# A change to a kernel

A Trainium2 kernel in raw Bass. Each change is traced through the code before it is run; then its result is given, and at the end why.

## The inputs

From the reference program:

~~~python
kernel_name = 'mk_hybrid_d2_jaxref_r8_ca6d5e'
~~~

The reference program's inputs, by name, type and shape:

~~~text
L0_attn_a_X: float32 [16, 256, 128]
L0_attn_a_W_q: float32 [128, 256]
L0_attn_a_W_k: float32 [128, 256]
L0_attn_a_W_v: float32 [128, 256]
L0_attn_a_W_o: float32 [256, 128]
L0_attn_a_lambda_q1: float32 [8, 16]
L0_attn_a_lambda_k1: float32 [8, 16]
L0_attn_a_lambda_q2: float32 [8, 16]
L0_attn_a_lambda_k2: float32 [8, 16]
L0_attn_a_rms_scale: float32 [32]
L0_attn_b_Wq: float32 [128, 128]
L0_attn_b_Wk: float32 [128, 128]
L0_attn_b_Wv: float32 [128, 128]
L0_attn_b_Wo: float32 [128, 128]
L0_ffn_gate_w: float32 [128, 8]
L0_ffn_gate_b: float32 [8]
L0_ffn_sh_w1: float32 [128, 512]
L0_ffn_sh_b1: float32 [512]
L0_ffn_sh_w2: float32 [512, 128]
L0_ffn_sh_b2: float32 [128]
L0_ffn_ew1: float32 [8, 128, 512]
L0_ffn_eb1: float32 [8, 512]
L0_ffn_ew2: float32 [8, 512, 128]
L0_ffn_eb2: float32 [8, 128]
L1_attn_a_Wq: float32 [128, 128]
L1_attn_a_bq: float32 [128]
L1_attn_a_Wk: float32 [128, 128]
L1_attn_a_bk: float32 [128]
L1_attn_a_Wv: float32 [128, 128]
L1_attn_a_bv: float32 [128]
L1_attn_b_gamma1: float32 [128]
L1_attn_b_W_in: float32 [384, 128]
L1_attn_b_conv_w: float32 [192, 1, 4]
L1_attn_b_conv_b: float32 [192]
L1_attn_b_W_gates: float32 [384, 192]
L1_attn_b_b_gates: float32 [384]
L1_attn_b_forget_base: float32 [192]
L1_attn_b_W_out: float32 [128, 192]
L1_attn_b_gamma2: float32 [128]
L1_attn_b_W_grow: float32 [512, 128]
L1_attn_b_W_shrink: float32 [128, 256]
L1_ffn_norm1_w: float32 [128]
L1_ffn_norm2_w: float32 [128]
L1_ffn_wq: float32 [128, 128]
L1_ffn_wk: float32 [128, 128]
L1_ffn_wv: float32 [128, 128]
L1_ffn_wo: float32 [128, 128]
L1_ffn_router_w: float32 [128, 8]
L1_ffn_sh_gate: float32 [128, 256]
L1_ffn_sh_up: float32 [128, 256]
L1_ffn_sh_down: float32 [256, 128]
L1_ffn_e_gate: float32 [8, 128, 256]
L1_ffn_e_up: float32 [8, 128, 256]
L1_ffn_e_down: float32 [8, 256, 128]
~~~

## The kernel

This version passes the check below. Parts that the changes do not touch are left out, as marked.

~~~python
from contextlib import ExitStack
import concourse.bass as bass
from concourse import mybir
F32 = mybir.dt.float32
F32R = mybir.dt.float32r
BF16 = mybir.dt.bfloat16
ALU = mybir.AluOpType
ACT = mybir.ActivationFunctionType
AX = mybir.AxisListType.X
P = 128
D = 128
SEQ = 256
NSEQ = 16
TPS = SEQ // P
# ... lines 15 to 21 left out
BIG = 1e30
class Chain:
    def __init__(self, eng, sem, base):
        self.eng, self.sem, self.base, self.n = eng, sem, base, 0
# ... lines 26 to 32 left out
    def sb(self, name, shape, dt=F32):
        return self.ctx.enter_context(self.nc.sbuf_tensor(name, shape, dt))
    def bank(self, name, banks=1):
        return self.ctx.enter_context(self.nc.psum_tensor(name, [P, 512 * banks], F32))
    def sem(self, name):
        s = self.nc.alloc_semaphore(name)
        self.sems.append(s)
        return s
# ... lines 41 to 45 left out
    st = Stage(nc)
# ... lines 47 to 73 left out
    X, ident, WH, WL = G["X"], G["ident"], G["WH"], G["WL"]
# ... lines 75 to 84 left out
    st = Stage(nc)
    sb, sem = (lambda n, s, d=F32: st.sb(f"{tag}_{n}", s, d)), (lambda n: st.sem(f"{tag}_{n}"))
# ... lines 87 to 89 left out
    mv = sb("mv", [P, TPB, 2])
    rs = sb("rs", [P, TPB])
    rs2 = sb("rs2", [P, TPB])
    xn = sb("xn", [P, TPB, D])
# ... lines 94 to 111 left out
    credit = sb("credit", [P, 16])
# ... lines 113 to 127 left out
    misc = st.bank(f"{tag}_misc")
# ... lines 129 to 202 left out
            def spread(b, e):
                act.wait_ge(wb_psum, b * E + e)
                act.wait_ge(out_free, b * (E + 1) + e - 1 + 2)
                act.activation(wbc[:, e % 2, :], wbb[:, :], ACT.Identity).then_inc(wb_copied, 1)
# ... lines 207 to 243 left out
            def stat(b):
                ch = Chain(dve, prep_chain, b * NPREP)
                for t in range(TPB):
                    last = dve.bn_stats(stats[:, t, :], SB_[:, b + 1, t, :])
                ch(last)
                dve.memset(spare[:, :], 0.0)
                for t in range(TPB):
                    last = dve.bn_aggr(mv[:, t, :], stats[:, t, :])
                last.then_inc(mv_ready, 1)
            def norm(b):
                dve.wait_ge(rstd_ready, b + 1)
                for t in range(TPB):
                    if gelu:
                        last = dve.tensor_scalar(xn[:, t, :], SB_[:, b + 1, t, :], mv[:, t, 0:1], rs[:, t:t + 1], ALU.subtract, ALU.mult)
                    else:
                        last = dve.tensor_scalar(xn[:, t, :], SB_[:, b + 1, t, :], rs[:, t:t + 1], None, ALU.mult)
                last.then_inc(xn_ready, 1)
            def split_x(b, q):
                dve.wait_ge(xT32_ready, b + 1)
                dve.tensor_copy(xh[q][:, :], xT[:, :]).then_inc(xhigh_ready, 1)
                dve.wait_ge(xhigh_ready, b + 1)
                dve.tensor_tensor(xl[q][:, :], xT[:, :], xh[q][:, :].bitcast(F32), ALU.subtract).then_inc(xT_ready, 1)
# ... lines 266 to 314 left out
            def spread(b, e):
                dve.wait_ge(wb_psum, b * E + e)
                dve.wait_ge(out_free, b * (E + 1) + e - 1 + 2)
                dve.tensor_copy(wbc[:, e % 2, :], wbb[:, :]).then_inc(wb_copied, 1)
# ... lines 319 to 435 left out
            def spread(b, e, q):
                pe.wait_ge(wb_copied, b * E + e)
                pe.matmul(wbb[:, :], selE[:, e - 1, :], cTh[q][:, :], start=True, stop=False)
                pe.matmul(wbb[:, :], selE[:, e - 1, :], cTl[q][:, :], start=False, stop=True).then_inc(wb_psum, 1)
# ... lines 440 to 475 left out
def make_globals(nc, ctx):
    G = {}
    G["X"] = ctx.enter_context(nc.sbuf_tensor("X", [P, NT, D], F32))
    G["Y"] = ctx.enter_context(nc.sbuf_tensor("Y", [P, NT, D], F32))
    G["ident"] = ctx.enter_context(nc.sbuf_tensor("ident", [P, P], F32))
    return G
def weight_memory(nc, ctx, G, tag, width):
    G["WH"] = ctx.enter_context(nc.sbuf_tensor(f"{tag}_WH", [P, (E + 1) * width], F32R))
    G["WL"] = ctx.enter_context(nc.sbuf_tensor(f"{tag}_WL", [P, (E + 1) * width], F32R))
def init_globals(nc, G, x, y=None):
    st = Stage(nc)
    loaded, cleared = st.sem("init_loaded"), st.sem("init_cleared")
    X, Y, ident = G["X"], G["Y"], G["ident"]
# ... lines 489 to 508 left out
    st = Stage(nc)
# ... lines 510 to 537 left out
def attention_stage(nc, tag, kind, G, w):
    X, Y, ident = G["X"], G["Y"], G["ident"]
    diff, full, masked = kind == "diff", kind == "full", kind != "full"
    NMAP, QUAD, NQ = 16, 4, 4
    DH, DV = (16, 32) if diff else (8, 8)
    GR = 64 if diff else 32
    NTL = NMAP * GR // P
    HPT = P // GR
    QT = QUAD // HPT
    KR = 3 * DH + 2
    NV = NMAP // 2 if diff else NMAP
# ... lines 549 to 555 stand in the diff
    S0 = PAD // TPS
    st = Stage(nc)
    sb, sem = (lambda n, s, d=F32: st.sb(f"{tag}_{n}", s, d)), (lambda n: st.sem(f"{tag}_{n}"))
    spare = sb("spare", [P, 1])
    epst = sb("epst", [P, 4])
    stats, mv = sb("stats", [P, TPS, 6]), sb("mv", [P, TPS, 2])
    rs, rs2, rs3 = sb("rs", [P, TPS]), sb("rs2", [P, TPS]), sb("rs3", [P, TPS])
# ... lines 563 to 577 stand in the diff
    rec = sb("rec", [P, TPS, NMAP])
    ctx = sb("ctx", [P, TPS, VW])
    cT = sb("cT", [P, NC * SEQ])
    cTh, cTl = sb("cTh", [P, NC * SEQ], F32R), sb("cTl", [P, NC * SEQ], F32R)
    credit = sb("credit", [P, 16])
# ... lines 583 to 594 left out
    rows = sb("rows", [P, 3, HPT])
    rvec = sb("rvec", [P, 3])
    colc = sb("colc", [P, 3])
# ... lines 598 to 629 stand in the diff
        @block.sync
        def _(sp):
# ... lines 632 to 635 left out
            sp.dma_start(raw[:, 2 * n + VW:].rearrange("p (c d) -> p c d", d=D), w["wo"].rearrange("(c p) d -> p c d", p=P)).then_inc(w_in, 16)
            if diff:
                for k, name in enumerate(("lambda_q1", "lambda_q2", "lambda_k1", "lambda_k2")):
                    sp.dma_start(lamr[:, k, :], w[name].rearrange("h d -> (h d)").unsqueeze(0).to_broadcast([P, NV * DH])).then_inc(w_in, 16)
                for k in range(P // DV):
# ... lines 641 to 646 stand in the diff
            pool.memset(epst[:, :], 1e-5)
            pool.memset(half[:, :], -0.5)
            pool.memset(padm[:, :, :, :, :], 0.0)
            pool.memset(epsr[:, :], 1e-6)
            pool.memset(nil[:, :], 0.0)
            pool.memset(inv_dv[:, :], 1.0 / DV)
            pool.memset(eps_dv[:, :], 1e-5)
            pool.memset(rows[:, :, :], -1.0)
# ... lines 655 to 661 stand in the diff
                pool.affine_select(out=rows[:, k, :], in_=rows[:, k, :], compare_op=ALU.is_ge, fill=0.0, base=-a,
                                   pattern=[[-GR, HPT]], channel_multiplier=1).then_inc(c_pool, 1)
            pool.wait_ge(c_pool, 4)
            for k, (a, z) in enumerate(((DH, 2 * DH), (2 * DH, 3 * DH), (3 * DH, 3 * DH + 2))):
# ... lines 666 to 675 stand in the diff
                pool.tensor_tensor(lame[:, :], econst[:, :], lams[:, :], ALU.pow).then_inc(c_pool, 1)
            pool.wait_ge(started, 1)
            def root(b):
# ... lines 679 to 682 left out
                if full:
                    ch(last)
                    ch(pool.tensor_tensor(rs2[:, :], rs[:, :], rs[:, :], ALU.mult))
                    ch(pool.tensor_tensor(rs3[:, :], rs2[:, :], mv[:, :, 1], ALU.mult))
# ... lines 687 to 698 stand in the diff
                pool.wait_ge(ss_ready, k + 1)
                pool.tensor_tensor(sm[:, :], ss[:, :], inv_dv[:, :], ALU.mult).then_inc(ss_mean, 1)
                pool.wait_ge(ss_mean, k * 2 + 1)
                pool.tensor_tensor(sm2[:, :], sm[:, :], eps_dv[:, :], ALU.add).then_inc(ss_mean, 1)
# ... lines 703 to 719 stand in the diff
                pool.wait_ge(y_done, NSEQ + 1)
                pool.tensor_tensor(XS[:, NSEQ + S0 - 1, :, :], XS[:, NSEQ + S0 - 1, :, :], YS[:, NSEQ + S0 - 1, :, :], ALU.add)
        @block.scalar
        def _(act):
            act.wait_ge(started, 1)
            def turned(m):
                act.wait_ge(misc_full, m + 1)
                act.activation(xT[:, :], misc[:, 0:SEQ], ACT.Identity, scale=insc[:, :] if full else 1.0).then_inc(misc_read, 1)
            def high(m, k, nqk):
                act.wait_ge(misc_full, m + 1)
                if k % 2:
                    act.activation(hi2[:, :], misc[:, :], ACT.Identity, bias=colc[:, 2:3]).then_inc(qk_high, 1)
                else:
                    act.activation(hi2[:, :], misc[:, :], ACT.Identity).then_inc(qk_high, 1)
            def values(m, q):
# ... lines 735 to 751 stand in the diff
            turned(lead["T"])
            for k in range(NTL):
                high(lead[f"QK{k}"], k, k)
            values(lead["V"], 0)
            with act.Fori(0, NSEQ // 2) as i:
                for p in range(2):
                    b = i * 2 + p
# ... lines 759 to 765 stand in the diff
                            elif name == "ctxT":
                                ctx_turned(use(b, name))
                            elif name == "V":
# ... lines 769 to 785 stand in the diff
            dve.wait_ge(w_in, NWIN)
# ... lines 787 to 794 stand in the diff
            dve.wait_ge(w_step, 1)
# ... lines 796 to 822 left out
            dve.memset(credit[:, 13:14], 0.0).then_inc(started, 1)
            dve.wait_ge(started, 1)
            def stat(b):
                for t in range(TPS):
                    last = dve.bn_stats(stats[:, t, :], XS[:, b + S0, t, :])
                last.then_inc(stat_step, 1)
                dve.wait_ge(stat_step, b + 1)
                dve.memset(spare[:, :], 0.0)
# ... lines 831 to 875 stand in the diff
                if diff:
                    dve.wait_ge(rr_ready, k + 1)
                    dve.tensor_tensor(ctx[:, :, :].rearrange("p t (h d) -> p (t h) d", d=DV), Dd[:, :, :, :].rearrange("p t h d -> p (t h) d"),
                                      rr[:, :].unsqueeze(2).to_broadcast([P, TPS * NV, DV]), ALU.mult).then_inc(ctx_ready, 1)
            def split_ctx(k, m):
                dve.wait_ge(misc_read, m + 1)
# ... lines 882 to 931 stand in the diff
            def product(out, pairs):
                for k, (sh, sl, mh_, ml) in enumerate(pairs):
# ... lines 934 to 937 left out
            def free_bank(m):
                pe.wait_ge(misc_read, m)
# ... lines 940 to 945 left out
            def project(b, m, k):
# ... lines 947 to 952 left out
                last.then_inc(misc_full, 1)
            def values(b, m):
                free_bank(m)
                for t in range(TPS):
# ... lines 957 to 1008 stand in the diff
                for c in range(NC):
                    for t in range(TPS):
                        last = pe.transpose(misc[:, (c * TPS + t) * P:(c * TPS + t + 1) * P], ctx[:, t, c * P:(c + 1) * P], ident[:, :])
                last.then_inc(misc_full, 1)
            def project_out(k, m):
                free_bank(m)
                pe.wait_ge(cT_ready, k + 1)
                for t in range(TPS):
                    last = product(misc[:, t * D:(t + 1) * D],
# ... lines 1018 to 1040 stand in the diff
                            elif name == "y":
                                project_out(b, use(b, name))
                            elif name == "T":
                                turn(b + 1, use(b, name))
                            elif name == "V":
# ... lines 1046 to 1055 stand in the diff
def attn_args(kind, a):
    if kind == "diff":
# ... lines 1058 to 1062 left out
def single_head_stage(nc, tag, G, w):
    X, ident = G["X"], G["ident"]
    XS = X[:, :, :].rearrange("p (s t) d -> p s t d", t=TPS)
    S0 = PAD // TPS
    SCALE = float(D) ** -0.5
    st = Stage(nc)
    sb, sem = (lambda n, s, d=F32: st.sb(f"{tag}_{n}", s, d)), (lambda n: st.sem(f"{tag}_{n}"))
    spare = sb("spare", [P, 1])
    epst = sb("epst", [P, 4])
    stats, mv, rs, rs2 = sb("stats", [P, TPS, 6]), sb("mv", [P, TPS, 2]), sb("rs", [P, TPS]), sb("rs2", [P, TPS])
    half = sb("half", [P, TPS])
    xn, xT = sb("xn", [P, TPS, D]), sb("xT", [P, SEQ])
    wq, wk, wv = sb("wq", [D, D]), sb("wk", [D, D]), sb("wv", [D, D])
    bq, bk, bv = sb("bq", [D, 1]), sb("bk", [D, 1]), sb("bv", [P, D])
    QT, KT, V = [sb(f"QT{k}", [P, SEQ]) for k in range(2)], [sb(f"KT{k}", [P, SEQ]) for k in range(2)], [sb(f"V{k}", [P, TPS, D]) for k in range(2)]
    m, nm, rsum, rinv = sb("m", [P, TPS]), sb("nm", [P, TPS]), sb("rsum", [P, TPS]), sb("rinv", [P, TPS])
    Pm, PT = sb("Pm", [P, TPS, SEQ]), sb("PT", [P, TPS, SEQ])
# ... lines 1080 to 1082 left out
    s_psum, m_ready, nm_ready, p_ready, pT_psum, pT_ready, rinv_ready, o_psum, x_done = [sem(n) for n in ("s_psum", "m_ready", "nm_ready", "p_ready", "pT_psum", "pT_ready", "rinv_ready", "o_psum", "x_done")]
# ... lines 1084 to 1096 left out
            def root(b):
                pool.wait_ge(mv_ready, b + 1)
                pool.tensor_tensor(rs2[:, :], mv[:, :, 1], epst[:, 0:mv.shape[1]], ALU.add).then_inc(var_ready, 1)
                pool.wait_ge(var_ready, b + 1)
                pool.tensor_tensor(rs[:, :], rs2[:, :], half[:, :], ALU.pow).then_inc(rstd_ready, 1)
# ... lines 1102 to 1133 left out
            def norm(b):
                for t in range(TPS):
                    last = dve.bn_stats(stats[:, t, :], XS[:, b + S0, t, :])
                last.then_inc(stat_step, 1)
                dve.wait_ge(stat_step, b + 1)
                dve.memset(spare[:, :], 0.0)
                for t in range(TPS):
                    last = dve.bn_aggr(mv[:, t, :], stats[:, t, :])
                last.then_inc(mv_ready, 1)
# ... lines 1143 to 1216 left out
    X, Y, ident, GT, VT = G["X"], G["Y"], G["ident"], G["GT"], G["VT"]
# ... lines 1218 to 1221 left out
    st = Stage(nc)
    sb, sem = (lambda n, s, d=F32: st.sb(f"{tag}_{n}", s, d)), (lambda n: st.sem(f"{tag}_{n}"))
    spare, credit = sb("spare", [P, 1]), sb("credit", [P, 2])
    epst = sb("epst", [P, 4])
    stats, mv, half = sb("stats", [P, TPB, 6]), sb("mv", [P, TPB, 2]), sb("half", [P, TPB])
    rs, r2, r3, rq = [sb(n, [P, TPB]) for n in ("rs", "r2", "r3", "rq")]
    xn, xT = sb("xn", [P, TPB, D]), sb("xT", [P, BLK])
# ... lines 1229 to 1244 left out
            def root(b):
                pool.wait_ge(mv_ready, b + 1)
                ch = Chain(pool, pool_chain, b * 4)
                ch(pool.tensor_tensor(r2[:, :], mv[:, :, 1], epst[:, 0:mv.shape[1]], ALU.add))
                ch(pool.tensor_tensor(rs[:, :], r2[:, :], half[:, :], ALU.pow))
                ch(pool.tensor_tensor(r3[:, :], rs[:, :], rs[:, :], ALU.mult))
                ch(pool.tensor_tensor(r2[:, :], r3[:, :], mv[:, :, 1], ALU.mult))
                pool.tensor_tensor(rq[:, :], r2[:, :], half[:, :], ALU.pow).then_inc(rstd_ready, 1)
# ... lines 1253 to 1269 left out
            def stat(b):
                for t in range(TPB):
                    last = dve.bn_stats(stats[:, t, :], XB[:, b + 1, t, :])
                last.then_inc(stat_step, 1)
                dve.wait_ge(stat_step, b + 1)
                dve.memset(spare[:, :], 0.0)
                for t in range(TPB):
                    last = dve.bn_aggr(mv[:, t, :], stats[:, t, :])
                last.then_inc(mv_ready, 1)
# ... lines 1279 to 1323 left out
    st = Stage(nc)
    sb, sem = (lambda n, s, d=F32: st.sb(f"{tag}_{n}", s, d)), (lambda n: st.sem(f"{tag}_{n}"))
# ... lines 1326 to 1329 left out
    credit = sb("credit", [HC, 6])
# ... lines 1331 to 1443 left out
    X, Y, ident = G["X"], G["Y"], G["ident"]
    XB = X[:, :, :].rearrange("p (b t) d -> p b t d", t=TPB)
    YB = Y[:, :, :].rearrange("p (b t) d -> p b t d", t=TPB)
    st = Stage(nc)
    sb, sem = (lambda n, s, d=F32: st.sb(f"{tag}_{n}", s, d)), (lambda n: st.sem(f"{tag}_{n}"))
    spare, credit = sb("spare", [P, 1]), sb("credit", [P, 2])
    stats, mv, half = sb("stats", [P, TPB, 6]), sb("mv", [P, TPB, 2]), sb("half", [P, TPB])
    rs, r2, r3 = [sb(n, [P, TPB]) for n in ("rs", "r2", "r3")]
    xn, xT = sb("xn", [P, TPB, D]), sb("xT", [P, BLK])
# ... lines 1453 to 1457 left out
    xT_psum, xT_ready, u_psum, gate_ready, m_ready, o_psum, x_done = [sem(n) for n in ("xT_psum", "xT_ready", "u_psum", "gate_ready", "m_ready", "o_psum", "x_done")]
# ... lines 1459 to 1468 left out
            def root(b):
                pool.wait_ge(mv_ready, b + 1)
                ch = Chain(pool, pool_chain, b * 2)
                ch(pool.tensor_tensor(r2[:, :], mv[:, :, 0], mv[:, :, 0], ALU.mult))
                ch(pool.tensor_tensor(r3[:, :], r2[:, :], mv[:, :, 1], ALU.add))
                pool.tensor_tensor(rs[:, :], r3[:, :], half[:, :], ALU.pow).then_inc(rstd_ready, 1)
                pool.tensor_tensor(XB[:, b + 1, :, :], XB[:, b + 1, :, :], YB[:, b + 1, :, :], ALU.add).then_inc(x_added, 1)
# ... lines 1476 to 1490 left out
            def stat(b):
                for t in range(TPB):
                    last = dve.bn_stats(stats[:, t, :], YB[:, b + 1, t, :])
                last.then_inc(stat_step, 1)
                dve.wait_ge(stat_step, b + 1)
                dve.memset(spare[:, :], 0.0)
                for t in range(TPB):
                    last = dve.bn_aggr(mv[:, t, :], stats[:, t, :])
                last.then_inc(mv_ready, 1)
            def norm(b):
                dve.wait_ge(rstd_ready, b + 1)
                for t in range(TPB):
                    last = dve.tensor_scalar(xn[:, t, :], YB[:, b + 1, t, :], rs[:, t:t + 1], None, ALU.mult)
                last.then_inc(xn_ready, 1)
# ... lines 1505 to 1590 left out
~~~

## The check

Each version is built for the chip and then run in the instruction-level simulator with its race detector on. The run must end, and the outputs must be finite and agree with the reference within bounds. A version can fail by a data race, a semaphore race, a deadlock, NaN or inf, wrong values, a read of memory that it has not written, or a refusal by the build. The simulator fills memory that was never written with NaN and refuses most reads of bytes that still belong to an earlier tile.

## Change 1, to the kernel above

~~~diff
--- before.py
+++ after.py
@@ -549,7 +549,10 @@
     VW = NV * DV
     NC = VW // P
     OV = DV + 1
-    RO = 1 if diff else 2
+    VG = 64 if diff else 32
+    NS = 2 if diff else 1
+    PW = 384 if masked else 512
+    NKU = NTL // 2
     SCALE = float(DH) ** -0.5
     XS = X[:, :, :].rearrange("p (s t) d -> p s t d", t=TPS)
     YS = Y[:, :, :].rearrange("p (s t) d -> p s t d", t=TPS)
@@ -563,15 +566,16 @@
     half, epsr = sb("half", [P, 32]), sb("epsr", [P, TPS])
     nil, inv_dv, eps_dv = sb("nil", [P, TPS * QUAD]), sb("inv_dv", [P, 16]), sb("eps_dv", [P, 16])
     xn = sb("xn", [P, TPS, D])
-    xhat = sb("xhat", [P, 2, TPS, D]) if full else None
     xT, xh, xl = sb("xT", [P, SEQ]), sb("xh", [P, SEQ], F32R), sb("xl", [P, SEQ], F32R)
     hi2 = sb("hi2", [P, 512], F32R)
     Q1 = [sb(f"Q1_{k}", [P, NTL * SEQ], F32R) for k in range(2)]
-    KS = [sb(f"KS_{k}", [P, NTL * SEQ], F32R) for k in range(2)]
+    kst = [sb(f"kst{k}", [P, 512], F32R) for k in range(2)]
+    KB = [sb(f"KB_{k}", [P, HPT, NTL * SEQ], F32R) for k in range(2)]
     Q2 = [sb(f"Q2_{k}", [P, QT * SEQ], F32R) for k in range(2)]
-    V = [sb(f"V_{k}", [P, TPS, NV, OV]) for k in range(2)]
-    Pm = [sb(f"Pm{k}", [P, 512]) for k in range(4)]
-    mx = sb("mx", [P, TPS, QUAD])
+    V = [sb(f"V_{k}", [P, TPS, NV, VG]) for k in range(2)]
+    Pm = [sb(f"Pm{k}", [P, QUAD, PW]) for k in range(2)]
+    OT = sb("OT", [P, NS * SEQ])
+    mx = [sb(f"mx{k}", [P, TPS, QUAD]) for k in range(2)]
     mh = sb("mh", [P, TPS, QUAD], F32R)
     padm = sb("padm", [P, QT, TPS, HPT, GR])
     O = sb("O", [P, TPS, NMAP, OV])
@@ -598,32 +602,37 @@
     insc = sb("insc", [P, 1])
     outsc = sb("outsc", [P, 1])
     if masked:
-        mf = sb("mf", [P, 2, 512])
-        identb, maskS, maskT = sb("identb", [P, P], BF16), sb("maskS", [P, 512], BF16), sb("maskT", [P, 512], BF16)
+        mf = Pm[0][:, :, :].rearrange("p j k -> p (j k)")[:, 0:5 * P].rearrange("p (c k) -> p c k", k=P)
+        identb, maskS, maskT = sb("identb", [P, P], BF16), sb("maskS", [P, 3, P], BF16), sb("maskT", [P, 2, P], BF16)
     sbank = [st.bank(f"{tag}_s{k}") for k in range(2)]
-    tbank = [st.bank(f"{tag}_t{k}") for k in range(4)]
+    tbank = [st.bank(f"{tag}_t{k}") for k in range(2)]
     misc = st.bank(f"{tag}_misc")
-    pvb = st.bank(f"{tag}_pv")
+    mbank, obank, bbank = st.bank(f"{tag}_mt"), st.bank(f"{tag}_ot"), st.bank(f"{tag}_ob")
     w_in, c_pool, w_step, started = sem("w_in"), sem("c_pool"), sem("w_step"), sem("started")
     mv_ready, rstd_ready, xhat_ready, xn_ready, xhigh, xT_ready = [sem(n) for n in ("mv_ready", "rstd_ready", "xhat_ready", "xn_ready", "xhigh", "xT_ready")]
     misc_full, misc_read = sem("misc_full"), sem("misc_read")
     qk_high = sem("qk_high")
     s_psum, s_free, m_ready, pool_chain = sem("s_psum"), sem("s_free"), sem("m_ready"), sem("pool_chain")
-    t_psum, t_free, p_free, o_free = sem("t_psum"), sem("t_free"), sem("p_free"), sem("o_free")
+    t_psum, t_free, p_used, o_free = sem("t_psum"), sem("t_free"), sem("p_used"), sem("o_free")
+    ot_read, ob_full, mt_full, mt_read, o_used = sem("ot_read"), sem("ob_full"), sem("mt_full"), sem("mt_read"), sem("o_used")
+    o_set = sem("o_set")
+    k_stacked, k_spread = sem("k_stacked"), [sem(f"k_spread{k}") for k in range(2)]
     norm_chain, ss_ready, rr_ready, ctx_ready = sem("norm_chain"), sem("ss_ready"), sem("rr_ready"), sem("ctx_ready")
     chigh, cT_ready, y_done = sem("chigh"), sem("cT_ready"), sem("y_done")
     m_high, ss_mean, stat_step = sem("m_high"), sem("ss_mean"), sem("stat_step")
     QK = [f"QK{k}" for k in range(NTL)]
-    free = [(1, 2), (1, 3)] + [(g, j) for g in (2, 3) for j in range(4)]
-    at = {(0, 2): "ctxT", (0, 3): "y", (1, 0): "T"} | dict(zip(free, QK + ["V"]))
-    before = ["T"] + QK + ["V", "mT"]
-    order = []
-    for g in range(NQ):
-        order += [at[g, j] for j in range(QUAD) if (g, j) in at] + [f"mT{g}"]
+    if diff:
+        at = dict(zip([(0, 2), (0, 3)] + [(1, j) for j in range(4)] + [(2, 0), (2, 1)], QK)) | {(2, 2): "V", (2, 3): "ctxT", (3, 1): "y"}
+    else:
+        at = dict(zip([(0, 2), (0, 3), (1, 0), (1, 1)], QK)) | {(1, 3): "V", (2, 1): "ctxT", (2, 3): "y"}
+    at[0, 0] = "T"
+    before = ["T"] + QK + ["V"]
+    order = [at[key] for key in sorted(at)]
     NM, N0 = len(order), len(before)
     lead = {n: k for k, n in enumerate(before)}
     def use(b, name):
         return b * NM + N0 + order.index(name)
+    KDMA = 16 * HPT * NKU // 2
     NROOT = 5 if full else 1
     NNORM = 5 if diff else 1
     with nc.Block() as block:
@@ -641,6 +650,18 @@
                     sp.dma_start(outsc[k * DV:(k + 1) * DV, :], w["rms_scale"].rearrange("(p a) -> p a", a=1)).then_inc(w_in, 16)
             if full:
                 sp.dma_start(insc[:, :], w["norm_w"].rearrange("(p a) -> p a", a=1)).then_inc(w_in, 16)
+            def spread(b, k, q):
+                sp.wait_ge(k_stacked, b * NKU + k + 1)
+                for r in range(HPT):
+                    sp.dma_start(KB[q][r * GR:(r + 1) * GR, r, k * 512:(k + 1) * 512].bitcast(F32), kst[k % 2][r * GR:(r + 1) * GR, :].bitcast(F32)).then_inc(k_spread[k % 2], 16)
+            for k in range(NKU):
+                spread(0, k, 0)
+            with sp.Fori(0, NSEQ // 2) as i:
+                for p in range(2):
+                    for k in range(NKU):
+                        spread(i * 2 + p + 1, k, 1 - p)
+            for k in range(2):
+                sp.wait_ge(k_spread[k], (NSEQ + 1) * KDMA)
         NWIN = 16 * (4 + (4 + P // DV if diff else 0) + (1 if full else 0))
         @block.gpsimd
         def _(pool):
@@ -655,7 +676,9 @@
             if diff:
                 pool.memset(econst[:, :], E_CONST)
             if masked:
-                pool.memset(mf[:, :, :], 0.0)
+                pool.memset(mf[:, 0:2, :], 0.0)
+                pool.memset(mf[:, 3:5, :], 0.0)
+                pool.memset(mf[:, 2:3, :], -BIG)
             pool.memset(credit[:, 15:16], 0.0).then_inc(c_pool, 1)
             pool.wait_ge(c_pool, 1)
             for k, (a, z) in enumerate(((DH, 2 * DH), (2 * DH, 3 * DH), (3 * DH, 3 * DH + 2))):
@@ -666,10 +689,10 @@
                 pool.affine_select(out=rows[:, k, :], in_=rows[:, k, :], compare_op=ALU.is_ge, fill=0.0, base=z - 1,
                                    pattern=[[GR, HPT]], channel_multiplier=-1)
             if masked:
-                pool.affine_select(out=mf[:, 0, :].rearrange("p (a b) -> p a b", a=2), in_=mf[:, 0, :].rearrange("p (a b) -> p a b", a=2),
-                                   compare_op=ALU.is_ge, fill=-BIG, base=0, pattern=[[P, 2], [-1, SEQ]], channel_multiplier=1)
-                pool.affine_select(out=mf[:, 1, :].rearrange("p (a b) -> p a b", a=2), in_=mf[:, 1, :].rearrange("p (a b) -> p a b", a=2),
-                                   compare_op=ALU.is_ge, fill=-BIG, base=0, pattern=[[-P, 2], [1, SEQ]], channel_multiplier=-1)
+                pool.affine_select(out=mf[:, 0:2, :], in_=mf[:, 0:2, :],
+                                   compare_op=ALU.is_ge, fill=-BIG, base=0, pattern=[[0, 2], [-1, P]], channel_multiplier=1)
+                pool.affine_select(out=mf[:, 3:5, :], in_=mf[:, 3:5, :],
+                                   compare_op=ALU.is_ge, fill=-BIG, base=0, pattern=[[0, 2], [1, P]], channel_multiplier=-1)
             pool.memset(credit[:, 14:15], 0.0).then_inc(c_pool, 1)
             if diff:
                 pool.wait_ge(w_step, 4)
@@ -687,12 +710,13 @@
                     ch(pool.tensor_tensor(rs2[:, :], rs3[:, :], epsr[:, :], ALU.add))
                     last = pool.tensor_tensor(rs3[:, :], rs2[:, :], half[:, 0:TPS], ALU.pow)
                 last.then_inc(rstd_ready, 1)
-            def maxima(q):
+            def maxima(q, r):
                 pool.wait_ge(s_free, 2 + (q + 1) * QUAD)
-                pool.tensor_tensor(mh[:, :, :], mx[:, :, :], nil[:, :].rearrange("p (t j) -> p t j", t=TPS), ALU.add).then_inc(m_high, 1)
+                pool.wait_ge(mt_full, q + 1)
+                pool.tensor_tensor(mh[:, :, :], mx[r][:, :, :], nil[:, :].rearrange("p (t j) -> p t j", t=TPS), ALU.add).then_inc(m_high, 1)
                 pool.wait_ge(m_high, q + 1)
                 src = mh[:, :, :].bitcast(F32).rearrange("p q (t r) -> p t q r", r=HPT)
-                raw_m = mx[:, :, :].rearrange("p q (t r) -> p t q r", r=HPT)
+                raw_m = mx[r][:, :, :].rearrange("p q (t r) -> p t q r", r=HPT)
                 pool.tensor_tensor(padm[:, :, :, :, 3 * DH], src, nil[:, :].rearrange("p (t q r) -> p t q r", t=QT, q=TPS), ALU.add)
                 pool.tensor_tensor(padm[:, :, :, :, 3 * DH + 1], raw_m, src, ALU.subtract).then_inc(m_ready, 1)
             def head_root(k):
@@ -703,17 +727,17 @@
                 pool.wait_ge(ss_mean, k * 2 + 2)
                 pool.tensor_tensor(rr[:, :], sm2[:, :], half[:, 0:TPS * NV], ALU.pow).then_inc(rr_ready, 1)
             root(0)
-            maxima(0)
+            root(1)
+            maxima(0, 0)
             with pool.Fori(0, NSEQ) as b:
-                if diff:
-                    head_root(b)
-                root(b + 1)
-                maxima(b * NQ + 1)
+                for g in range(NQ):
+                    maxima(b * NQ + g + 1, (g + 1) % 2)
+                    if diff and g == 1:
+                        head_root(b)
                 if full:
                     pool.wait_ge(y_done, b + 1)
                     pool.tensor_tensor(XS[:, b + S0 - 1, :, :], XS[:, b + S0 - 1, :, :], YS[:, b + S0 - 1, :, :], ALU.add)
-                for g in range(1, NQ):
-                    maxima(b * NQ + g + 1)
+                root(b + 2)
             if diff:
                 head_root(NSEQ)
             if full:
@@ -735,17 +759,24 @@
                 act.wait_ge(misc_full, m + 1)
                 act.activation(V[q][:, :, :, 0:DV], misc[:, 0:TPS * VW].rearrange("p (t h d) -> p t h d", t=TPS, d=DV),
                                ACT.Identity).then_inc(misc_read, 1)
-            def exp(hg, r):
-                act.wait_ge(t_psum, hg + 1)
-                act.wait_ge(p_free, hg + 1)
-                act.activation(Pm[r][:, :], tbank[r][:, :], ACT.Exp, scale=SCALE).then_inc(t_free, 1)
-            def context(gq, g, r, k):
-                act.wait_ge(p_free, 4 + (gq + 1) * QUAD)
+            def exp(n, j, r):
+                act.wait_ge(t_psum, n * QUAD + j + 1)
+                if j == 0:
+                    act.wait_ge(p_used, n + 1)
+                act.activation(Pm[r][:, j, :], tbank[j % 2][:, 0:PW], ACT.Exp, scale=SCALE).then_inc(t_free, 1)
+            def products(n):
+                act.wait_ge(p_used, n + 2)
+                act.wait_ge(ob_full, n + 1)
+                act.activation(OT[:, :], obank[:, 0:NS * SEQ], ACT.Identity).then_inc(ot_read, 1)
+            def context(n, g, k):
+                act.wait_ge(ob_full, n + 1)
                 if g == 0:
-                    act.wait_ge(ctx_ready, k + 1)
-                act.activation(O[:, :, g * QUAD:(g + 1) * QUAD, :],
-                               pvb[:, r * 256:r * 256 + TPS * QUAD * OV].rearrange("p (t h d) -> p t h d", t=TPS, d=OV),
-                               ACT.Identity).then_inc(o_free, 1)
+                    act.wait_ge(o_used, k + 1)
+                for s in range(NS):
+                    last = act.activation(O[:, :, g * QUAD:(g + 1) * QUAD, :].rearrange("p t (h s) d -> p s t h d", s=NS)[:, s],
+                                          bbank[:, s * SEQ:(s + 1) * SEQ].rearrange("p (t h d) -> p t h d", t=TPS, d=VG)[:, :, :, 0:OV],
+                                          ACT.Identity)
+                last.then_inc(o_free, 1)
             def ctx_turned(m):
                 act.wait_ge(misc_full, m + 1)
                 act.activation(cT[:, :], misc[:, 0:NC * SEQ], ACT.Identity, scale=outsc[:, :] if diff else 1.0).then_inc(misc_read, 1)
@@ -759,7 +790,11 @@
                     for g in range(NQ):
                         gq = b * NQ + g
                         for j in range(QUAD):
-                            exp(gq * QUAD + j, j)
+                            exp(gq, j, g % 2)
+                            if j == 0:
+                                context(gq, (g + 2) % 4, b)
+                            elif j == 2:
+                                products(gq)
                             name = at.get((g, j), "")
                             if name == "T":
                                 turned(use(b, name))
@@ -769,17 +804,24 @@
                                 values(use(b, name), 1 - p)
                             elif name.startswith("QK"):
                                 high(use(b, name), int(name[2:]), None)
-                        context(gq, g, g % RO, b)
+            context(NSEQ * NQ, 2, None)
+            products(NSEQ * NQ)
+            context(NSEQ * NQ + 1, 3, None)
             ctx_turned(NSEQ * NM + N0)
         @block.vector
         def _(dve):
-            for j, s in enumerate([s_free] * 2 + [t_free] * 4 + [p_free] * 4 + [o_free] * RO):
+            for j, s in enumerate([s_free] * 2 + [t_free] * 2 + [p_used, o_free, ot_read, mt_full, mt_read]):
                 dve.memset(credit[:, j:j + 1], 0.0).then_inc(s, 1)
             for k in range(2):
+                dve.memset(V[k][:, :, :, DV:VG], 0.0)
+                dve.memset(KB[k][:, :, :].bitcast(F32), 0.0)
+            dve.memset(V[1][:, :, :, 0:DV], 0.0).then_inc(o_set, 1)
+            dve.memset(O[:, :, :, :], 1.0)
+            dve.memset(OT[:, :], 1.0)
+            dve.memset(Pm[1][:, :, :], 1.0)
+            dve.wait_ge(o_set, 1)
+            for k in range(2):
                 dve.memset(V[k][:, :, :, DV:OV], 1.0)
-            dve.memset(O[:, :, :, :], 1.0)
-            if full:
-                dve.memset(xhat[:, :, :, :], 0.0)
             for n in range(2):
                 for k in range(2):
                     dve.memset(wqk[n][k][:, :].bitcast(F32), 0.0)
@@ -787,8 +829,8 @@
             dve.wait_ge(c_pool, 5)
             if masked:
                 dve.tensor_copy(identb[:, :], ident[:, :])
-                dve.tensor_copy(maskS[:, :], mf[:, 0, :])
-                dve.tensor_copy(maskT[:, :], mf[:, 1, :])
+                dve.tensor_copy(maskS[:, :, :], mf[:, 0:3, :])
+                dve.tensor_copy(maskT[:, :, :], mf[:, 3:5, :])
             dve.tensor_copy(wv[0][:, :], raw[:, 2 * NMAP * DH:2 * NMAP * DH + VW])
             dve.tensor_copy(wo[0][:, :], raw[:, 2 * NMAP * DH + VW:])
             dve.reduce_sum(rvec[:, :], rows[:, :, :], AX).then_inc(w_step, 1)
@@ -831,45 +873,58 @@
                 for t in range(TPS):
                     last = dve.bn_aggr(mv[:, t, :], stats[:, t, :])
                 last.then_inc(mv_ready, 1)
-            def norm(b, q):
+            def norm(b):
                 dve.wait_ge(rstd_ready, b + 1)
                 for t in range(TPS):
-                    last = dve.tensor_scalar(xhat[:, q, t, :] if full else xn[:, t, :], XS[:, b + S0, t, :], mv[:, t, 0:1], rs[:, t:t + 1], ALU.subtract, ALU.mult)
+                    last = dve.tensor_scalar(YS[:, b + S0, t, :] if full else xn[:, t, :], XS[:, b + S0, t, :], mv[:, t, 0:1], rs[:, t:t + 1], ALU.subtract, ALU.mult)
                 if full:
                     last.then_inc(xhat_ready, 1)
                     dve.wait_ge(xhat_ready, b + 1)
                     for t in range(TPS):
-                        last = dve.tensor_scalar(xn[:, t, :], xhat[:, q, t, :], rs3[:, t:t + 1], None, ALU.mult)
+                        last = dve.tensor_scalar(xn[:, t, :], YS[:, b + S0, t, :], rs3[:, t:t + 1], None, ALU.mult)
                 last.then_inc(xn_ready, 1)
             def split_x(b, m):
                 dve.wait_ge(misc_read, m + 1)
                 dve.tensor_copy(xh[:, :], xT[:, :]).then_inc(xhigh, 1)
                 dve.wait_ge(xhigh, b + 1)
                 dve.tensor_tensor(xl[:, :], xT[:, :], xh[:, :].bitcast(F32), ALU.subtract).then_inc(xT_ready, 1)
-            def stack(b, m, k, q):
+            def stack(b, m, k, q, lead_in=False):
                 dve.wait_ge(qk_high, b * NTL + k + 1)
                 n, c = k % 2, slice((k // 2) * 512, (k // 2 + 1) * 512)
-                dve.scalar_tensor_tensor((KS if n else Q1)[q][:, c], hi2[:, :].bitcast(F32), colc[:, n:n + 1], misc[:, :], ALU.mult, ALU.add).then_inc(misc_read, 1)
-            def top(hg, j):
-                dve.wait_ge(s_psum, hg + 1)
-                dve.reduce_max(mx[:, :, j], sbank[j % 2][:, :].rearrange("p (t k) -> p t k", t=TPS), AX).then_inc(s_free, 1)
-            def with_max(m, g, q):
-                dve.wait_ge(misc_full, m + 1)
+                if n:
+                    u = k // 2
+                    if u >= 2 or not lead_in:
+                        dve.wait_ge(k_spread[u % 2], b * KDMA + u // 2 * 16 * HPT)
+                    dve.scalar_tensor_tensor(kst[u % 2][:, :], hi2[:, :].bitcast(F32), colc[:, 1:2], misc[:, :], ALU.mult, ALU.add).then_inc(misc_read, 1)
+                    dve.wait_ge(misc_read, m + 1)
+                    dve.memset(credit[:, 11:12], 0.0).then_inc(k_stacked, 1)
+                else:
+                    dve.scalar_tensor_tensor(Q1[q][:, c], hi2[:, :].bitcast(F32), colc[:, 0:1], misc[:, :], ALU.mult, ALU.add).then_inc(misc_read, 1)
+            def top(n, j, r, lead_in=False):
+                dve.wait_ge(s_psum, n * QUAD + j + 1)
+                if j == 0 and not lead_in:
+                    dve.wait_ge(m_ready, n - 1)
+                dve.reduce_max(mx[r][:, :, j], sbank[j % 2][:, :].rearrange("p (t k) -> p t k", t=TPS), AX).then_inc(s_free, 1)
+            def with_max(n, g, q):
+                dve.wait_ge(mt_full, n + 2)
                 c = slice(g * QT * SEQ, (g + 1) * QT * SEQ)
-                dve.tensor_tensor(Q2[g % 2][:, :], Q1[q][:, c].bitcast(F32), misc[:, 0:QT * SEQ], ALU.add).then_inc(misc_read, 1)
+                dve.tensor_tensor(Q2[g % 2][:, :], Q1[q][:, c].bitcast(F32), mbank[:, 0:QT * SEQ], ALU.add).then_inc(mt_read, 1)
             def normalise(k):
                 ch = Chain(dve, norm_chain, k * NNORM)
-                dve.wait_ge(o_free, RO + k * NQ)
+                dve.wait_ge(o_free, 3 + k * NQ)
                 ch(dve.reciprocal(rec[:, :, :], O[:, :, :, DV]))
                 if not diff:
                     dve.tensor_tensor(ctx[:, :, :].rearrange("p t (h d) -> p t h d", d=DV), O[:, :, :, 0:DV],
                                       rec[:, :, :].unsqueeze(3).to_broadcast([P, TPS, NMAP, DV]), ALU.mult).then_inc(ctx_ready, 1)
+                    dve.wait_ge(ctx_ready, k + 1)
+                    dve.memset(credit[:, 10:11], 0.0).then_inc(o_used, 1)
                     return
                 ch(dve.tensor_tensor(rec[:, :, :], rec[:, :, :], wmap[:, :, :].rearrange("p h s -> p (h s)").unsqueeze(1).to_broadcast([P, TPS, NMAP]), ALU.mult))
                 ch(dve.tensor_tensor(T2[:, :, :, :], O[:, :, :, 0:DV], rec[:, :, :].unsqueeze(3).to_broadcast([P, TPS, NMAP, DV]), ALU.mult))
                 tv = T2[:, :, :, :].rearrange("p t (h s) d -> p (t h) s d", s=2)
                 dv_ = Dd[:, :, :, :].rearrange("p t h d -> p (t h) d")
                 ch(dve.tensor_tensor(dv_, tv[:, :, 0, :], tv[:, :, 1, :], ALU.add))
+                dve.memset(credit[:, 10:11], 0.0).then_inc(o_used, 1)
                 ch(dve.tensor_tensor(T2[:, 0, :, :], dv_, dv_, ALU.mult))
                 dve.reduce_sum(ss[:, :], T2[:, 0, :, :], AX).then_inc(ss_ready, 1)
             def normalise2(k):
@@ -882,50 +937,56 @@
                 dve.tensor_copy(cTh[:, :], cT[:, :]).then_inc(chigh, 1)
                 dve.wait_ge(chigh, k + 1)
                 dve.tensor_tensor(cTl[:, :], cT[:, :], cTh[:, :].bitcast(F32), ALU.subtract).then_inc(cT_ready, 1)
-            def add_y(k, m, q):
+            def add_y(k, m):
                 dve.wait_ge(misc_full, m + 1)
                 y = misc[:, 0:SEQ].rearrange("p (t d) -> p t d", d=D)
                 if full:
-                    dve.tensor_tensor(YS[:, k + S0 - 1, :, :], y, xhat[:, q, :, :], ALU.add).then_inc(misc_read, 1)
+                    dve.tensor_tensor(YS[:, k + S0 - 1, :, :], y, YS[:, k + S0 - 1, :, :], ALU.add).then_inc(misc_read, 1)
                     dve.wait_ge(misc_read, m + 1)
                     dve.memset(credit[:, 12:13], 0.0).then_inc(y_done, 1)
                 else:
                     dve.tensor_tensor(XS[:, k + S0 - 1, :, :], XS[:, k + S0 - 1, :, :], y, ALU.add).then_inc(misc_read, 1)
             stat(0)
-            norm(0, 0)
+            norm(0)
             split_x(0, lead["T"])
             for k in range(NTL):
-                stack(0, lead[f"QK{k}"], k, 0)
-            for j in range(QUAD):
-                top(j, j)
-            with_max(lead["mT"], 0, 0)
+                stack(0, lead[f"QK{k}"], k, 0, lead_in=True)
+            dve.wait_ge(misc_full, lead["T"] + 1)
+            stat(1)
+            norm(1)
+            for n in range(2):
+                for j in range(QUAD):
+                    top(n, j, n, lead_in=True)
+            with_max(0, 0, 0)
             with dve.Fori(0, NSEQ // 2) as i:
                 for p in range(2):
                     b = i * 2 + p
                     for g in range(NQ):
                         gq = b * NQ + g
                         for j in range(QUAD):
-                            top((gq + 1) * QUAD + j, j)
+                            top(gq + 2, j, g % 2)
                             name = at.get((g, j), "")
-                            if (g, j) == (0, 0):
+                            if (g, j) == (0, 1):
+                                split_x(b + 1, use(b, "T"))
+                            elif (g, j) == (1, 1):
                                 normalise(b)
-                            elif (g, j) == (0, 1):
+                            if (g, j) == (1, 3):
                                 normalise2(b)
-                                stat(b + 1)
-                            elif name == "ctxT":
+                            elif (g, j) == (3, 0):
+                                stat(b + 2)
+                            elif (g, j) == (3, 3):
+                                norm(b + 2)
+                            if name == "ctxT":
                                 split_ctx(b, use(b, name))
                             elif name == "y":
-                                add_y(b, use(b, name), 1 - p)
-                                norm(b + 1, 1 - p)
-                            elif (g, j) == (1, 1):
-                                split_x(b + 1, use(b, "T"))
+                                add_y(b, use(b, name))
                             elif name.startswith("QK"):
                                 stack(b + 1, use(b, name), int(name[2:]), 1 - p)
-                        with_max(use(b, f"mT{g}"), (g + 1) % NQ, p if g < NQ - 1 else 1 - p)
+                        with_max(gq + 1, (g + 1) % NQ, p if g < NQ - 1 else 1 - p)
             normalise(NSEQ)
             normalise2(NSEQ)
             split_ctx(NSEQ, NSEQ * NM + N0)
-            add_y(NSEQ, NSEQ * NM + N0 + 1, 1)
+            add_y(NSEQ, NSEQ * NM + N0 + 1)
         @block.tensor
         def _(pe):
             pe.wait_ge(started, 1)
@@ -957,52 +1018,58 @@
                     c = slice(t * P, (t + 1) * P)
                     last = product(misc[:, t * VW:(t + 1) * VW], [(xh[:, c], xl[:, c], wv[0][:, :], wv[1][:, :])])
                 last.then_inc(misc_full, 1)
-            def rows_of(j):
-                r0 = (j % HPT) * GR
-                return slice(r0, r0 + KR)
-            def score(hg, g, j, q):
-                pe.wait_ge(s_free, hg + 1)
-                o, r = sbank[j % 2], rows_of(j)
+            def keys_spread(b, g):
+                k = g * QT // 2
+                pe.wait_ge(k_spread[k % 2], b * KDMA + (k // 2 + 1) * 16 * HPT)
+            def score(n, g, j, q):
+                pe.wait_ge(s_free, n * QUAD + j + 1)
+                o = sbank[j % 2]
                 c0 = (g * QT + j // HPT) * SEQ
-                if masked:
-                    pe.matmul(o[:, :], identb[:, :], maskS[:, :], start=True, stop=True)
                 for t in range(TPS):
                     nk = P if masked and t == 0 else SEQ
-                    last = pe.matmul(o[:, t * SEQ:t * SEQ + nk], Q1[q][r, c0 + t * P:c0 + (t + 1) * P], KS[q][r, c0:c0 + nk],
-                                     start=not masked, stop=True, skip_group_check=masked)
+                    last = pe.matmul(o[:, t * SEQ:t * SEQ + nk], Q1[q][:, c0 + t * P:c0 + (t + 1) * P], KB[q][:, j % HPT, c0:c0 + nk],
+                                     start=True, stop=True)
+                    if masked:
+                        last = pe.matmul(o[:, t * (SEQ + P):t * (SEQ + P) + P], identb[:, :], maskS[:, t, :], start=False, stop=True, skip_group_check=True)
                 last.then_inc(s_psum, 1)
-            def score_t(hg, g, j, q):
-                pe.wait_ge(t_free, hg + 1)
-                o, r = tbank[j], rows_of(j)
+            def score_t(n, g, j, q):
+                pe.wait_ge(t_free, n * QUAD + j + 1)
+                if j == 0:
+                    pe.wait_ge(mt_read, n + 2)
+                o = tbank[j % 2]
                 c0 = (g * QT + j // HPT) * SEQ
                 c2 = (j // HPT) * SEQ
-                if masked:
-                    pe.matmul(o[:, :], identb[:, :], maskT[:, :], start=True, stop=True)
                 for t in range(TPS):
                     q0 = P if masked and t == 1 else 0
-                    last = pe.matmul(o[:, t * SEQ + q0:(t + 1) * SEQ], KS[q][r, c0 + t * P:c0 + (t + 1) * P], Q2[g % 2][r, c2 + q0:c2 + SEQ],
-                                     start=not masked, stop=True, skip_group_check=masked)
+                    last = pe.matmul(o[:, t * SEQ:(t + 1) * SEQ - q0], KB[q][:, j % HPT, c0 + t * P:c0 + (t + 1) * P], Q2[g % 2][:, c2 + q0:c2 + SEQ],
+                                     start=True, stop=True)
+                    if masked:
+                        last = pe.matmul(o[:, t * SEQ:t * SEQ + P], identb[:, :], maskT[:, t, :], start=False, stop=True, skip_group_check=True)
                 last.then_inc(t_psum, 1)
-            def weigh(hg, gq, g, j, q):
-                pe.wait_ge(t_free, hg + 1 + 4)
-                if j == 0:
-                    pe.wait_ge(o_free, gq + 1)
-                h = (g * QUAD + j) // (2 if diff else 1)
-                for t in range(TPS):
-                    o0 = (g % RO) * 256 + (t * QUAD + j) * OV
-                    nk = 1 if masked and t == 0 else TPS
-                    for s in range(nk):
-                        last = pe.matmul(pvb[:, o0:o0 + OV], Pm[j][:, s * SEQ + t * P:s * SEQ + (t + 1) * P], V[q][:, s, h, :],
-                                         start=s == 0, stop=s == nk - 1)
-                last.then_inc(p_free, 1)
-            def turn_max(q, m):
-                free_bank(m)
-                pe.wait_ge(m_ready, q + 1)
+            def weigh(n, g, q):
+                pe.wait_ge(t_free, 2 + n * QUAD)
+                pe.wait_ge(ot_read, n + 1)
+                for s in range(TPS):
+                    q0 = P if masked and s == 1 else 0
+                    for h in range(QUAD // NS):
+                        last = pe.matmul(obank[h * VG:(h + 1) * VG, 0:NS * SEQ].rearrange("p (s q) -> p s q", s=NS)[:, :, q0:],
+                                         V[q][:, s, g * QUAD // NS + h, :], Pm[g % 2][:, h * NS:(h + 1) * NS, s * SEQ:(s + 1) * SEQ - q0],
+                                         start=s == 0, stop=True, skip_group_check=s > 0, tile_position=(0, h * VG))
+                last.then_inc(p_used, 1)
+            def turn_back(n):
+                pe.wait_ge(ot_read, n + 2)
+                pe.wait_ge(o_free, n + 2)
+                for c in range(NS * TPS):
+                    last = pe.transpose(bbank[:, c * P:(c + 1) * P], OT[:, c * P:(c + 1) * P], ident[:, :])
+                last.then_inc(ob_full, 1)
+            def turn_max(n):
+                pe.wait_ge(mt_read, n + 1)
+                pe.wait_ge(m_ready, n + 1)
                 for u in range(QT):
                     for t in range(TPS):
                         c = (u * TPS + t) * P
-                        last = pe.transpose(misc[:, c:c + P], padm[:, u, t, :, :].rearrange("p r g -> p (r g)"), ident[:, :])
-                last.then_inc(misc_full, 1)
+                        last = pe.transpose(mbank[:, c:c + P], padm[:, u, t, :, :].rearrange("p r g -> p (r g)"), ident[:, :])
+                last.then_inc(mt_full, 1)
             def turn_ctx(k, m):
                 free_bank(m)
                 pe.wait_ge(ctx_ready, k + 1)
@@ -1018,23 +1085,36 @@
                                    [(cTh[:, c * SEQ + t * P:c * SEQ + (t + 1) * P], cTl[:, c * SEQ + t * P:c * SEQ + (t + 1) * P],
                                      wo[0][:, c * D:(c + 1) * D], wo[1][:, c * D:(c + 1) * D]) for c in range(NC)])
                 last.then_inc(misc_full, 1)
+            if masked:
+                for k in range(2):
+                    pe.matmul(sbank[k][:, P:2 * P], identb[:, :], maskS[:, 2, :], start=True, stop=True)
+            for c in range(NS * TPS):
+                last = pe.transpose(bbank[:, c * P:(c + 1) * P], OT[:, c * P:(c + 1) * P], ident[:, :])
+            last.then_inc(ob_full, 1)
             turn(0, lead["T"])
             for k in range(NTL):
                 project(0, lead[f"QK{k}"], k)
             values(0, lead["V"])
-            pe.wait_ge(misc_read, lead["V"])
-            for j in range(QUAD):
-                score(j, 0, j, 0)
-            turn_max(0, lead["mT"])
+            for g in range(2):
+                keys_spread(0, g)
+                for j in range(QUAD):
+                    score(g, g, j, 0)
+            turn_max(0)
             with pe.Fori(0, NSEQ // 2) as i:
                 for p in range(2):
                     b = i * 2 + p
                     for g in range(NQ):
-                        gq = b * NQ + g
-                        pe.wait_ge(misc_read, use(b, f"mT{g - 1}") + 1 if g else b * NM + N0)
+                        n = b * NQ + g
+                        keys_spread(b if g < 2 else b + 1, (g + 2) % NQ)
                         for j in range(QUAD):
-                            score((gq + 1) * QUAD + j, (g + 1) % NQ, j, p if g < NQ - 1 else 1 - p)
-                            score_t(gq * QUAD + j, g, j, p)
+                            score(n + 2, (g + 2) % NQ, j, p if g < 2 else 1 - p)
+                            score_t(n, g, j, p)
+                            if j == 1:
+                                weigh(n, (g - 1) % NQ, p if g else 1 - p)
+                            elif j == 2:
+                                turn_max(n + 1)
+                            elif j == 3:
+                                turn_back(n)
                             name = at.get((g, j), "")
                             if name == "ctxT":
                                 turn_ctx(b, use(b, name))
@@ -1046,10 +1126,8 @@
                                 values(b + 1, use(b, name))
                             elif name.startswith("QK"):
                                 project(b + 1, use(b, name), int(name[2:]))
-                        for j in range(QUAD):
-                            if j == 2:
-                                turn_max(gq + 1, use(b, f"mT{g}"))
-                            weigh(gq * QUAD + j, gq, g, j, p)
+            weigh(NSEQ * NQ, 3, 1)
+            turn_back(NSEQ * NQ)
             turn_ctx(NSEQ, NSEQ * NM + N0)
             project_out(NSEQ, NSEQ * NM + N0 + 1)
     st.close()
~~~

### Trace

1. Hunks in order.
   - Constants: `RO` goes; `VG`, `NS`, `PW`, `NKU` arrive.
   - SBUF: `xhat`, `KS` go; `kst`, `KB`, `OT` come; `V`, `Pm`, `mx` are reshaped.
   - `mf` becomes a view of `Pm[0]`, and the masks are cut into 128-column blocks.
   - PSUM: `tbank` falls to 2, and `mbank`, `obank`, `bbank` replace `pvb`.
   - Semaphores: `p_used`, `ot_read`, `ob_full`, `mt_full`, `mt_read`, `o_used`, `o_set`, `k_stacked`, `k_spread` are new. The `at` slots are redrawn and `mT` leaves `misc`.
   - SP gains `spread` DMAs. Pool `maxima` and `root` move, ACT gains `products`, DVE looks two groups ahead, and PE gains `turn_back` and a new `weigh`.

2. Banks and credits. 2 + 2 + 1 + 3 = 8 banks, which is exactly PSUM. Credits take columns 0 to 8; 10 to 15 serve other memsets in a width of 16. SBUF growth in diff: KB 32768 against KS 16384, kst +4096, V about +4000, Pm 12288 against 8192, OT +2048. That is about 30 KiB; the total cannot be formed because lines are left out.

3. Probability chain. Is `Pm` overwritten too early? `exp(n,0)` waits `p_used >= n+1`. The credit gives 1 and `weigh(n-1)` gives n+1, and that call read the buffer of n-2, the same parity. `weigh(n)` waits `t_free >= 2+4n`, so all exps of n-1 are in. For n=0 it reads `Pm[1]` ones and `V[1]`, both set before `started`. At n=64 it needs 258, and the credits plus 256 exps give 258.

4. Output chain. `weigh(n)` waits `ot_read >= n+1`, which is `products(n-1)`. `products(n)` waits `p_used >= n+2` and `ob_full >= n+1`, so `obank` is complete and OT has been read by `turn_back(n-1)`. `turn_back(n)` waits `ot_read >= n+2` and `o_free >= n+2`, the latter from `context(n)`. The first `bbank` comes from the lead transposes of OT=1. At the tail, `context(65)` needs `ob_full` 66, given by `turn_back(64)`. `normalise(16)` needs 67 = 1 + 66 contexts. The counts meet exactly.

5. O reuse. `context(4b+2)` writes group 0 of sequence b after `o_used >= b+1`, given by `normalise(b)`. That one waits `o_free >= 3+4b`, given by `context(4b+1)`. In diff the increment follows `ch(...)` on `Dd`, past the T2 operation that reads O. `Chain`'s body is left out, but its existing use orders the dependent operations.

6. Maxima. `maxima(q)` waits for all tops of q and `mt_full >= q+1`, which is `turn_max(q-1)`, so padm and mh are free. `top(n,0)` waits `m_ready >= n-1`, which is `maxima(n-2)`, the last reader of `mx[n%2]`. `turn_max(n)` waits `mt_read >= n+1`, which is `with_max(n-1)`. `score_t(n,0)` waits n+2, which is `with_max(n)`. Q2 parity: `with_max(n)` follows `turn_max(n)`, which PE issued after `score_t(n-2)`; the Trainium skill says matmuls complete in program order. Closed.

7. Key spread. `KDMA` in diff is 16·2·4/2 = 64, with units 0 and 2 on semaphore 0 at 32 each. In the others it is 16·4·2/2 = 64, one unit per semaphore. Can two units' increments mix on one semaphore? The Trainium skill warns that in-flight DMAs sharing one can satisfy a wait early. Here `stack` of unit u waits `k_spread[u%2] >= b*KDMA + u//2*16*HPT` before writing `kst`, so unit 2 starts only once unit 0 has landed. The HPT transfers of one unit are awaited together. The end wait of 17·64 = 1088 matches spreads of sequences 0 to 16.

8. KB write after read: sequence b+1 writes `KB[1-p]`, last read by `score_t(4b-1)`. QK1 is projected at (0,3), after `score_t(4b,3)` on PE, then high, stack, `k_stacked`, DMA. Ordered. Q1 of each unit is stacked before its K on DVE, so `keys_spread` covers Q1 as well. In diff, groups 0 and 1 of b+1 are scored at g=2, 3 with units 0 and 1; QK0 to QK3 sit at (0,2) to (1,1). Units 2 and 3 (QK4 to QK7) end at (2,1), before the next g=0.

9. Block-diagonal arithmetic. KB is zeroed, then rows r·GR of slot r are filled, so a 128-row contraction adds zeros from the other heads. Q1, Q2 and kst rows are all written; the spare rows come from zeroed weights and padm.

10. Masks. `start=True` writes `o[0:128]`, and the mask adds at 0; t=1 writes 256:512, and the mask adds at 384. The second start clears the whole bank's bits, but t=0 is already complete. Columns 128:256 keep the -BIG put there by the lead matmul, because start clears bits and not data (the Trainium skill's PSUM page). Transposed: 0:256 with the mask at 0, 256:384 with the mask at 256, and exp reads 384. `mf` is 640 wide inside 1536 and is copied out before `started`.

11. `weigh` geometry. Non-diff heads write 32-partition quadrants at 0, 32, 64, 96, and diff heads write 64 at 0 and 64. Each start clears only its own quadrants, and s=1 adds. In diff, 2·256 = 512 columns fit one bank. `turn_back` and the `(h s)` view of O restore the same head order. V's columns DV:VG are zeroed, then `o_set` is awaited before the ones column.

12. V reuse. Values of b+1 write `V[1-p]` at (1,3) or (2,2), after `products(4b)` saw `weigh(4b)` finish. The next reader, `weigh(4b+5)`, waits for exps that ACT issued after the values.

13. Slots and deadlock. `turn(b+1)` at (0,0) needs `norm(b+1)`, done at (3,3) of b-1 or in the lead. `split_x` at (0,1) waits for ACT at (0,0). DVE (3,3) waits for `root(b+2)`, behind `maxima(4b+4)`, which needs tops from g=2 and `turn_max(4b+3)` from PE at g=2. `normalise2` at (1,3) waits for `head_root` after `maxima(4b+2)`, also ready. `y_done` comes at (2,3). No cycle appears. xn is overwritten only after `split_x(b+1)` proved the transpose done; the lead waits `misc_full`.

14. Edges. `stat(b+2)` reaches `XS[17+S0]`, one slot beyond before. PAD and NT are left out; stages using `XB[:, b+1]` suggest a full pad block. In full, `add_y(0)` now reads `YS[S0-1]`, where formerly zeroed `xhat` was read. Whether `init_globals` clears Y's pad is in left-out lines; this rests open. Real YS slots are written by `norm` long before `add_y`, and the pool adds after `y_done`.

15. Weighing. Every printed count closes. The riskiest new accesses are the KB DMAs, closed by `pe.wait_ge(k_spread[k % 2], ...)` with the stack's own wait, and the pad reads of step 14, which only unseen lines decide. The forecast is that the version passes.

Verdict before the run: it passes the check (chance of passing: 77 in 100).

### Result

The version passed the check.

## Why change 1 passed

A near version was refused by the build:

~~~text
ValueError: only gpsimd can initiate dmas that cast (dtypes that differ, or float32r to float32r), but attempted to cast in_=AP(tensor=SBTensorHandle(name='A1_kst0', shape=VecI64([128, 512]), dtype=dt.float32r, base_partition=0, manual_sbuf_range=None, manual_base_name=None, donated_from=None), offset=0, ap=[[512, 64], [1, 512]], const_val=None, runtime_checks=(), dep_tracking_offset=None) to out=AP(tensor=SBTensorHandle(name='A1_KB_0', shape=VecI64([128, 2, 2048]), dtype=dt.float32r, base_partition=0, manual_sbuf_range=None, manual_base_name=None, donated_from=None), offset=0, ap=[[4096, 64], [1, 512]], const_val=None, runtime_checks=(), dep_tracking_offset=None)
[cut]
~~~

From that version to this one (the hunks that bear on the fault; 8 others are left out):

~~~diff
--- before.py
+++ after.py
@@ -654,5 +654,5 @@
                 sp.wait_ge(k_stacked, b * NKU + k + 1)
                 for r in range(HPT):
-                    sp.dma_start(KB[q][r * GR:(r + 1) * GR, r, k * 512:(k + 1) * 512], kst[k % 2][r * GR:(r + 1) * GR, :]).then_inc(k_spread[k % 2], 16)
+                    sp.dma_start(KB[q][r * GR:(r + 1) * GR, r, k * 512:(k + 1) * 512].bitcast(F32), kst[k % 2][r * GR:(r + 1) * GR, :].bitcast(F32)).then_inc(k_spread[k % 2], 16)
             for k in range(NKU):
                 spread(0, k, 0)
~~~

The version holds because the copies that fill `KB` are legal on the SP queue and ordered at both ends. `kst` and `KB` are both declared `F32R`. In the near version `spread` passed them to `sp.dma_start` as declared, and the build stopped: "only gpsimd can initiate dmas that cast (dtypes that differ, or float32r to float32r)", naming `A1_kst0` and `A1_KB_0`. The Trainium skill's DMA page gives the same rule: a float32r source is read as float32, so a float32r destination always casts, and a cast needs GpSimd. Equal dtype names are thus not enough. The passing line ends both operands in `.bitcast(F32)`, which makes the transfer a plain float32 copy.

Order then rests on three waits. `spread` waits `k_stacked` before it reads `kst`. `stack` waits `k_spread[u % 2]` before it rewrites `kst`, so unit 2 starts after unit 0 has landed. `keys_spread` waits `b * KDMA + (k // 2 + 1) * 16 * HPT` before a score reads `KB`. `KDMA` is 64 for both head layouts, and the final wait of 17 · 64 = 1088 matches all copies on each semaphore.

The near version was refused while being built, so none of its values or races were run.

On a chip. No chip run of this version is shown, and a pass in the simulator leaves that open.

The trace in hindsight. The forecast was right. Step 7 decided the ordering of the new copies, and its counts recount correctly. No step asked whether an `F32R` to `F32R` copy may be issued from SP, which is the fault the near version's run showed.

Step 2 is false in "That is about 30 KiB": the removed `mf` (4096 bytes) and the smaller masks (768 bytes) were not subtracted; the net growth in diff is 25760 bytes, about 25 KiB.

Steps 2, 5 and 14 touched left-out lines: the SBUF total, the body of `Chain`, and the pad slots. The pass settles that the kernel fits, and that the checker found no unordered access through `Chain` and no unwritten pad read.

To carry over. When a change adds a DMA between `F32R` tiles on the SP queue, check that both operands are bitcast to `F32`; matching float32r dtypes still count as a cast, which only GpSimd may issue.
